# A change to a kernel

A Trainium2 kernel in raw Bass. Each change is traced through the code before it is run; then its result is given, and at the end why.

## The inputs

From the reference program:

~~~python
kernel_name = 'mk_gnn_resnorm_d2_gnn_r8_02f851'
~~~

The reference program's inputs, by name, type and shape:

~~~text
x: float32 [6250, 128]
src: int32 [206250]
dst: int32 [206250]
edge_type_4: int32 [206250]
node_type_3: int32 [6250]
L0_gnn_Wk: float32 [3, 128, 128]
L0_gnn_bk: float32 [3, 128]
L0_gnn_Wq: float32 [3, 128, 128]
L0_gnn_bq: float32 [3, 128]
L0_gnn_Wv: float32 [3, 128, 128]
L0_gnn_bv: float32 [3, 128]
L0_gnn_Wa: float32 [3, 128, 128]
L0_gnn_ba: float32 [3, 128]
L0_gnn_rel_pri: float32 [4, 8]
L0_gnn_rel_att: float32 [4, 8, 16, 16]
L0_gnn_rel_msg: float32 [4, 8, 16, 16]
L0_gnn_skip: float32 [3]
L0_gnn_ln_g: float32 [3, 128]
L0_gnn_ln_b: float32 [3, 128]
L1_gnn_eps: float32 []
L1_gnn_W1: float32 [128, 128]
L1_gnn_b1: float32 [128]
L1_gnn_g1: float32 [128]
L1_gnn_be1: float32 [128]
L1_gnn_W2: float32 [128, 128]
L1_gnn_b2: float32 [128]
L1_gnn_g2: float32 [128]
L1_gnn_be2: float32 [128]
~~~

## The kernel

This version passes the check below. Parts that the changes do not touch are left out, as marked.

~~~python
from contextlib import ExitStack
import concourse.bass as bass
from concourse import mybir
F32 = mybir.dt.float32
BF16 = mybir.dt.bfloat16
F16 = mybir.dt.float16
I32 = mybir.dt.int32
ALU = mybir.AluOpType
ACT = mybir.ActivationFunctionType
AX = mybir.AxisListType
P = 128
HEADS = 8
DK = 16
RELS = 4
TYPES = 3
STEPS = 16
SLOTS = 4
# ... lines 18 to 27 left out
SUMW = P + HEADS
ROWW = P + 2 * HEADS + 1
class Chain:
    def __init__(self, eng, sem):
        self.eng, self.sem, self.base, self.n = eng, sem, 0, 0
    def then(self, ins):
        ins.then_inc(self.sem, 1)
        self.n += 1
        self.eng.wait_ge(self.sem, self.base + self.n)
    def mark(self, ins):
        ins.then_inc(self.sem, 1)
        self.n += 1
    def reach(self):
        self.eng.wait_ge(self.sem, self.base + self.n)
    def enter(self, i, per):
        self.start, self.per = self.base + self.n, per
# ... lines 44 to 47 left out
def gnn_kernel(nc, x, src, dst, edge_type, node_type, Wk, bk, Wq, bq, Wv, bv, Wa, ba, rel_pri, rel_att,
               rel_msg, skip, ln_g, ln_b, eps, W1, b1, g1, be1, W2, b2, g2, be2, out):
    N = x.shape[0]
    E = src.shape[0]
    NB = -(-N // P)
    LASTN = N - (NB - 1) * P
    NT = -(-E // P)
    TAIL = NT * P - E
    SG = -(-(NT + NB - 1) // P)
    S = SG * P
# ... lines 58 to 62 left out
    PADNODE = NB * P - 1
    EC = 7
# ... lines 65 to 71 stand in the diff
    AROUNDS = 4 * -(-(NT + NW - 1) // (4 * STRIDE))
    ASTEPS = AROUNDS * STRIDE
# ... lines 74 to 82 left out
    dst_p = dram("dst_p", (NT, P), I32).ap()
# ... lines 84 to 96 left out
    with ExitStack() as ctx:
        def sb(name, shape, dt=F32):
            return ctx.enter_context(nc.sbuf_tensor(name, shape, dt))[:, :]
        sems = {}
        def sem(name):
            if name not in sems:
                sems[name] = ctx.enter_context(nc.semaphore(name))
            return sems[name]
        psum = ctx.enter_context(nc.psum_tensor("psum", [P, 8 * 512], F32))[:, :]
        bank = [psum[:, i * 512:(i + 1) * 512] for i in range(8)]
# ... lines 107 to 111 left out
        X = sb("X", [P, NB * P])
        acc_s = sb("acc", [P, max(NB * SUMW, NPAD + TYPES * P)])
# ... lines 114 to 121 left out
        hot = part(2 * STEPS * P)
        rows = part(STEPS * ROWW)
        prod = part(2 * 4 * P)
        hotT = part(8 * P).bitcast(BF16)
# ... lines 126 to 129 left out
        ends = part(STEPS * 2 * STEPS + 8)
        listed = part(SLOTS * ROWW)
        att, fwd, seg, shifted = part(P), part(P), part(P), part(P)
# ... lines 133 to 135 left out
        ident = sb("ident", [P, P])
        identb = sb("identb", [P, P], BF16)
        ones1 = sb("ones1", [1, P])
        Wa_s = sb("Wa_s", [P, TYPES * P])
        pri = sb("pri", [P, RELS])
        W12 = sb("W12", [P, 2 * P])
# ... lines 142 to 152 stand in the diff
        step_f = sb("step_f", [P, SG])
        stat = sb("stat", [P, 8 * EC + EC * HEADS])
        pcol = sb("pcol", [P, 1])
        onesb = sb("onesb", [P, 1], BF16)
        tile_last = sb("tile_last", [P, SG], I32)
        chunk_last = sb("chunk_last", [P, 1], I32)
        edge_tile = sb("edge_tile", [P, AG], I32)
        window8 = sb("window8", [P, AG])
        virtual = sb("virtual", [P, AG])
        keyslot = sb("keyslot", [P, ARING])
# ... lines 163 to 200 stand in the diff
        pad_s = prod[:, 0:REC]
# ... lines 202 to 244 left out
        types2_i = Qf[0:TYPES, 0:NPAD].bitcast(I32)
        onehot3b = Qf[0:TYPES, 0:NPAD]
# ... lines 247 to 314 left out
        block = ctx.enter_context(nc.Block())
# ... lines 316 to 321 stand in the diff
                             a.rearrange("(a b) -> a b", a=FULLE)).then_inc(sem("edges_copied"), 16)
            sp.wait_ge(sem("tails_set"), 3)
            for p, t in ((dst_p, tail_d), (src_p, tail_z), (typ_p, tail_z)):
# ... lines 325 to 335 stand in the diff
                with sp.Fori(0, NT) as t:
                    sp.wait_ge(sem("tile_counted"), t + 1)
                    sp.dma_start(edge3[:, 0:1], dst_p[bass.ds(t, 1), :].rearrange("o e -> e o")).then_inc(sem("count_loaded"), 16)
                with sp.Fori(0, NT) as t:
                    sp.wait_ge(sem("tile_free"), t + 1)
                    sp.wait_ge(sem("tile_ranked"), t + 1)
                    for j, a in enumerate((dst_p, src_p, typ_p)):
                        sp.dma_start(edge3[:, j:j + 1], a[bass.ds(t, 1), :].rearrange("o e -> e o")).then_inc(sem("place_loaded"), 16)
                    sp.dma_start(row_i, dst_p[bass.ds(t, 1), :].to_broadcast([P, P])).then_inc(sem("place_loaded"), 16)
                sp.wait_ge(sem("tile_free"), NT + 1)
# ... lines 346 to 353 stand in the diff
            sp.dma_start(tile_last[0:NT - 1 - whole * P, whole:whole + 1],
                         dst_p[whole * P:NT - 1, P - 1:P]).then_inc(sem("plan_moved"), 16)
            sp.dma_start(chunk_last[0:NCHUNK - 1, :],
                         dst_p[CHUNK - 1:(NCHUNK - 1) * CHUNK:CHUNK, P - 1:P]).then_inc(sem("plan_moved"), 16)
            def store_table(b, u):
                sp.wait_ge(sem("tabk_copied"), b + 1)
                sp.sem_inc(sem("taken"), 1)
                sp.wait_ge(sem("tabv_copied"), b + 3)
                sp.sem_inc(sem("taken"), 1)
                sp.dma_start(kvtab.rearrange("(n r) f -> n (r f)", r=RELS)[bass.ds(b * P, P), :],
                             tab_s[u]).then_inc(sem(f"tab_stored{u}"), 16)
            def free_table(u, count):
                sp.wait_ge(sem(f"tab_stored{u}"), 16 * count)
                sp.sem_inc(sem("tab_free"), 1)
            sp.sem_inc(sem("tab_free"), 2)
# ... lines 369 to 373 left out
            free_table(0, NK // 2 + 1)
            sp.wait_ge(sem("blk_made"), 1)
            sp.dma_start(blk_d[0:ROUNDS].rearrange("(g k) s -> g (k s)", g=SG), blkT[:, :]).then_inc(sem("blk_stored"), 16)
            sp.wait_ge(sem("blk_stored"), 16)
# ... lines 378 to 387 stand in the diff
                load_blks(k, u, "blk_loaded")
                sp.dma_start(rec_slot[u], rec_d[bass.ds(k, 1)].rearrange("o e c -> (o e) c")).then_inc(sem(f"rec_loaded{u}"), 16)
                sp.dma_start(reset_slot[u][:, 0:P], reset_d[bass.ds(k * STEPS, STEPS), :].unsqueeze(1)
                             .to_broadcast([STEPS, HEADS, P])).then_inc(sem(f"reset_loaded{u}"), 16)
            for g in range(SG):
                sp.wait_ge(sem("reca_copied"), g + 1)
# ... lines 394 to 408 stand in the diff
            sp.wait_ge(sem("counts_hot"), SG + AG + 3)
# ... lines 410 to 428 left out
            def load_list(lo, hi):
                for j in range(4):
                    of = list_d[j][8:].rearrange("(g i s) c -> s i g c", i=P // 8, s=2)
                    for s_ in range(2):
                        sp.dma_start(pl[2 * j + s_:P:8, lo:hi], of[s_][:, lo:hi]).then_inc(sem("list_loaded"), 16)
# ... lines 434 to 438 left out
            sp.dma_start(types2_i[:, 0:N], node_type.partition_broadcast(TYPES)).then_inc(sem("types_loaded"), 16)
# ... lines 440 to 476 left out
            def store_out(lo, n, cnt):
                sp.dma_start(out[lo * P:(lo + n) * P, :].rearrange("(b p) f -> p b f", p=P),
                             X.rearrange("p (b f) -> p b f", f=P)[:, lo:lo + n, :]).then_inc(sem("out_stored"), 16)
# ... lines 480 to 482 left out
            sp.dma_start(out[NK * P:N, :], X[0:LASTN, NK * P:NB * P]).then_inc(sem("out_stored"), 16)
            sp.wait_ge(sem("out_stored"), 16 * (NB // EC + 1))
        @block.gpsimd
        def _(pool):
            POOL_ = mybir.EngineType.Pool
            made = sem("patterns_made")
            pool.iota(iota_i, [[1, P]], base=0, channel_multiplier=0).then_inc(made, 1)
            pool.iota(misc_i[:, 0:SG], [[P, SG]], base=0, channel_multiplier=1).then_inc(made, 1)
            pool.iota(misc_i[:, SG:SG + 1], [[0, 1]], base=0, channel_multiplier=1).then_inc(made, 1)
# ... lines 492 to 501 left out
                    pool.sem_inc(sem("tile_free"), 1)
            def gather(to, table, idx):
                return pool.indirect_dma_start(to, None, table, bass.IndirectOffsetOnAxis(ap=idx, axis=0))
            pool.wait_ge(sem("tiles_made"), 1)
            for g in range(SG):
                for w, table in ((2, dst_p), (3, src_p), (4, typ_p)):
                    gather(W(w)[:, g * P:(g + 1) * P].bitcast(I32), table,
                           tile_i[:, g:g + 1]).then_inc(sem("rows_gathered"), 16)
            pool.wait_ge(sem("tab_free"), NB + 2)
            pool.wait_ge(sem("reca_copied"), SG)
            pool.wait_ge(sem("recb_copied"), SG)
            pool.wait_ge(sem("rec_stored"), 16)
# ... lines 514 to 527 left out
            pool.iota(mtile_i, [[1, MS]], base=0, channel_multiplier=0).then_inc(made, 1)
            pool.iota(mlast_i, [[1, LG - 1]], base=1, channel_multiplier=0).then_inc(made, 1)
# ... lines 530 to 533 left out
            g_, link = nc.gpsimd, Chain(pool, sem("pool_chain"))
# ... lines 535 to 557 left out
        def _(act):
# ... lines 559 to 586 stand in the diff
                act.wait_ge(sem("xm_turned"), b + 1)
                copy(xmT[u], bank[u][:, 0:384]).then_inc(sem("xmT_copied"), 1)
# ... lines 589 to 617 stand in the diff
                act.wait_ge(sem("hot_turned"), 2 * k + half + 1)
                copy(hotT[:, half * 1024:(half + 1) * 1024], bank[3].bitcast(BF16)).then_inc(sem("hotT_copied"), 1)
# ... lines 620 to 635 left out
            for w, to in ((0, mT), (1, keyT)):
                for c in range(-(-LG // 4)):
                    n = min(LG - 4 * c, 4) * P
                    act.wait_ge(sem("list_turned"), w * (-(-LG // 4)) + c + 1)
                    copy(to[:, c * 512:c * 512 + n], bank[c][0:HEADS, 0:n]).then_inc(sem("list_taken"), 1)
# ... lines 641 to 690 left out
            for m, y in ((0, y1), (1, y2)):
# ... lines 692 to 698 left out
                for lo, hi in CH:
                    act.activation(y[:, lo:hi], y[:, lo:hi], ACT.Relu, bias=stat[:, 3:4],
                                   scale=stat[:, 2:3]).then_inc(sem("relu_done"), 1)
# ... lines 702 to 716 left out
        def _(pe):
            mm, turn = nc.tensor.matmul, nc.tensor.transpose
            PE_ = mybir.EngineType.PE
            pe.wait_ge(sem("descents_counted"), 1)
            mm(bank[0][0:1, 0:1], before_f[:, 0:1], ones_f[:, 0:1], start=True, stop=True).then_inc(sem("descents_summed"), 1)
            pe.wait_ge(sem("order_checked"), 1)
            unsorted = pe.value_load(unsorted_i[:, :])
            with pe.If(unsorted > 0):
                with pe.Fori(0, NT) as t:
                    pe.wait_ge(sem("digits_hot"), t + 1)
                    mm(bank[0][:, 0:NB], one_lo, one_hi, start=True, stop=True).then_inc(sem("count_made"), 1)
                pe.wait_ge(sem("counts_made"), 1)
                mm(bank[0][:, 0:NB], earlier, counts, start=True, stop=True)
                mm(bank[0][:, 128:128 + NB], ones_f, counts, start=True, stop=True).then_inc(sem("prefix_made"), 1)
                with pe.Fori(0, NT) as t:
                    pe.wait_ge(sem("digits2_hot"), t + 1)
                    turn(bank[1][:, 0:P], one_lo, ident).then_inc(sem("lo_turned"), 1)
                    pe.wait_ge(sem("loT_copied"), t + 1)
                    mm(bank[0][:, 0:NB], one_loT, nextp, start=True, stop=True)
                    mm(bank[0][:, 128:128 + NB], one_lo, one_hi, start=True, stop=True).then_inc(sem("base_made"), 1)
            pe.wait_ge(sem("last_made"), 1)
            for c in range(-(-NT // 512)):
                n = min(NT - c * 512, 512)
                mm(bank[c][0:NB, 0:n], ones1[:, 0:NB], last_row[:, c * 512:c * 512 + n],
# ... lines 741 to 788 stand in the diff
                    pe.wait_ge(sem("reca_copied"), g - 1)
                    pe.wait_ge(sem("recb_copied"), g - 1)
                for j, w in enumerate((7, 1, 2, 9)):
                    last = turn(bank[g % 2 * 2][:, j * P:(j + 1) * P], W(w)[:, g * P:(g + 1) * P], ident)
# ... lines 793 to 796 left out
            def turn_hot(k, par, half):
                pe.wait_ge(sem("hot_made"), 4 * k + 2 * half + 2)
# ... lines 799 to 1007 left out
        def _(dve):
            v = nc.vector
# ... lines 1010 to 1040 stand in the diff
            dve.wait_ge(sem("order_checked"), 1)
            unsorted = dve.value_load(unsorted_i[:, :])
# ... lines 1043 to 1050 left out
            with dve.If(unsorted > 0):
# ... lines 1052 to 1072 left out
                with dve.Fori(0, NT) as t:
# ... lines 1074 to 1086 left out
                    then_s(v.tensor_tensor(before_f, bank[0][:, 0:NB], one_hi, ALU.mult))
                    then_s(v.tensor_reduce(base_f, before_f, AX.X, ALU.add))
                    then_s(v.tensor_tensor(base_f, base_f, rank, ALU.add))
                    then_s(v.tensor_copy(place_i, base_f))
# ... lines 1091 to 1096 stand in the diff
            for c in range(-(-NT // 512)):
                n = min(NT - c * 512, 512)
                dve.wait_ge(sem("last_spread"), c + 1)
                last = v.tensor_scalar(below[:, c * 512:c * 512 + n], bank[c][0:NB, 0:n], pcol[0:NB], None, ALU.is_lt)
# ... lines 1101 to 1103 left out
            v.tensor_scalar(diag, ident[0:NB, 0:NB], small[0:NB, 0:1], None, ALU.mult).then_inc(sem("starts_made"), 1)
# ... lines 1105 to 1108 left out
            then(v.tensor_reduce(small[:, SG:2 * SG], passed3, AX.X, ALU.add))
            then(v.tensor_tensor(small[:, 0:SG], step_f, small[:, SG:2 * SG], ALU.subtract))
            then(v.tensor_scalar(small[:, 0:SG], small[:, 0:SG], float(NT - 1), None, ALU.min))
            v.tensor_copy(tile_i, small[:, 0:SG]).then_inc(sem("tiles_made"), 1)
# ... lines 1113 to 1140 stand in the diff
                parts = [Qsplit[:, bass.ds(b * (3 * P) + j * P, P)] for j in range(3)]
                link.mark(v.tensor_scalar(parts[0], q, 0.0, None, ALU.add))
# ... lines 1143 to 1166 stand in the diff
                v.tensor_scalar(w[6], w[3].bitcast(I32), 0.0, None, ALU.add)
                then(v.tensor_scalar(w[7], w[4].bitcast(I32), 0.0, None, ALU.add))
                then(v.scalar_tensor_tensor(w[8], w[6], float(RELS), w[7], ALU.mult, ALU.add))
                then(v.tensor_scalar(w[7], w[5], small[:, bass.ds(2 * SG + g, 1)], None, ALU.subtract))
                then(v.tensor_scalar(w[0], w[7], 0.0, None, ALU.is_ge))
                then(v.scalar_tensor_tensor(w[0], w[7], float(P - 1), w[0], ALU.is_le, ALU.mult))
            def heads_and_ends(g):
# ... lines 1174 to 1182 left out
                then(v.tensor_tensor(w[1], w[1], w[0], ALU.mult))
            def table_loop(first, count, arrays):
                with dve.Fori(0, count) as i:
                    link.enter(i, 8 + (9 if arrays else 0))
# ... lines 1187 to 1202 stand in the diff
            if looped > along:
                table_loop(0, looped - along, False)
            dve.wait_ge(sem("rows_gathered"), 16 * 3 * SG)
# ... lines 1206 to 1226 stand in the diff
                v.tensor_copy(to[:, C_KVROW].bitcast(I32), of[:, 1])
# ... lines 1228 to 1239 left out
            for g in range(SG):
                if g >= 2:
                    dve.wait_ge(sem("counts_used"), g - 1)
                v.tensor_scalar(cmp[g % 2], itw, reach_f[:, g:g + 1], None, ALU.is_ge).then_inc(sem("counts_hot"), 1)
# ... lines 1244 to 1261 left out
            for g in range(AG):
                if g >= 2:
                    dve.wait_ge(sem("counts_used"), SG + g)
                v.tensor_scalar(cmp[g % 2][:, 0:NV], itw[:, 0:NV], wide[:, g:g + 1], None, ALU.is_ge).then_inc(sem("counts_hot"), 1)
            dve.wait_ge(sem("counts_used"), SG + AG)
            v.tensor_scalar(cmp[1][0:NCHUNK - 1, 0:NV], itw[0:NCHUNK - 1, 0:NV], first_f[0:NCHUNK - 1], None,
                            ALU.is_ge).then_inc(sem("counts_hot"), 1)
# ... lines 1269 to 1287 left out
            def one_hot_quad(par, u, q, made):
                key = rec_col(u, C_KEY)[:, 4 * q:4 * q + 4]
                v.tensor_tensor(hot[:, (par * STEPS + 4 * q) * P:(par * STEPS + 4 * q + 4) * P]
                                .rearrange("e (t n) -> e t n", n=P),
                                iota_f.unsqueeze(1).to_broadcast([P, 4, P]), spread(key, P),
                                ALU.is_equal).then_inc(made, 1)
            def one_hot(par, u, made):
# ... lines 1295 to 1301 stand in the diff
            v.memset(ends, 0.0)
            v.memset(hot[:, STEPS * P:2 * STEPS * P], 0.0)
            v.memset(rows, 0.0).then_inc(sem("msg_ready"), 1)
# ... lines 1305 to 1313 left out
            with dve.Fori(0, ROUNDS // SLOTS) as i:
                for u in range(SLOTS):
# ... lines 1316 to 1320 left out
                    def product(q):
                        dve.wait_ge(sem("q_spread"), 4 * k + q + 1)
                        v.tensor_tensor(pr[q % 2].rearrange("e (t c) -> e t c", c=P), kv3[:, 4 * q:4 * q + 4, 0:P],
                                        bank[Q_BANK[q]].rearrange("e (t c) -> e t c", c=P),
                                        ALU.mult).then_inc(sem("q_used"), 1)
                    def head_sums(q):
                        dve.wait_ge(sem("q_used"), 4 * k + q + 1)
                        v.tensor_reduce(att[:, q * 32:q * 32 + 32], pr[q % 2].rearrange("e (a d) -> e a d", d=DK),
                                        AX.X, ALU.add).then_inc(sem("att_made"), 1)
# ... lines 1330 to 1431 left out
            def merge_hot(r, par, j, tiles):
                v.tensor_scalar(hot[:, (par * MERGES + j) * P:(par * MERGES + j + 1) * P], iota_f,
                                mbase[:, bass.ds(r * MERGES + j, 1)], keyf[:, bass.ds(tiles[j], 1)],
                                ALU.add, ALU.is_equal).then_inc(sem("mhot_made"), 1)
# ... lines 1436 to 1451 left out
            dve.wait_ge(sem("macc_done"), MR * MERGES + 1)
# ... lines 1453 to 1459 stand in the diff
                then(last)
# ... lines 1461 to 1486 left out
            def gain_types(i):
                v.tensor_scalar(types_n, onehot3b[:, bass.ds(i * EW, EW)], 0.0, None, ALU.add).then_inc(sem("gains_used"), 1)
# ... lines 1489 to 1531 left out
            for b in range(-(-AG // 4)):
# ... lines 1533 to 1537 left out
                s_ = src_rows[:, b * 512:b * 512 + n]
# ... lines 1539 to 1655 left out
~~~

## The check

Each version is built for the chip and then run in the instruction-level simulator with its race detector on. The run must end, and the outputs must be finite and agree with the reference within bounds. A version can fail by a data race, a semaphore race, a deadlock, NaN or inf, wrong values, a read of memory that it has not written, or a refusal by the build. The simulator fills memory that was never written with NaN and refuses most reads of bytes that still belong to an earlier tile. The race detector takes semaphore waits and drains, with what follows from them, as order. Queue order serves between TensorE's matmuls and transposes, except in the row-tile case below; on another engine it does not order a compute instruction's write after an earlier compute instruction's read, whatever the distance. It also counts as data races, when nothing orders them, two engines on one PSUM bank and 32-partition quadrant, reads included; two matmuls from different row tiles of one tiling mode into one bank and quadrant; and two Pool instructions in which different Q7 cores both read or both write the same 16 partitions, the cores being counted from each operand's start partition. A wait on an engine's compute instruction covers its earlier compute instructions. Most reads of SBUF or PSUM bytes last written under another tensor's name are refused, padding included.

## Change 1, to the kernel above

~~~diff
--- before.py
+++ after.py
@@ -65,7 +65,8 @@
     assert NB % EC == 0 and NB % 2 == 1 and PADNODE >= N and TAIL > 0 and ROUNDS % SLOTS == 0 and SG > 2
     assert 2 * STEPS * SLOTS == P
     NPAD = NB * P
-    NCONST = 49
+    NCONST = 43
+    NLATE = 13
     NW = NPAD // WIN
     WC = NB * WIN
     AG = -(-(NT + NW - 1) // P)
@@ -142,11 +143,10 @@
         bias3 = sb("bias3", [TYPES, 6 * P])
         cols = sb("cols", [P, 8])
         skip_s = sb("skip_s", [P, TYPES])
-        ntype_i = sb("ntype_i", [P, NB], I32)
         ntype_f = sb("ntype_f", [P, NB])
-        tmask = sb("tmask", [P, TYPES * NB])
+        tmask = sb("tmask", [P, TYPES * NB + 1])
         gate = sb("gate", [P, NB])
-        tcol = sb("tcol", [TYPES, 1])
+        split9 = sb("split9", [3 * TYPES, 6])
         small = sb("small", [P, 3 * SG])
         misc_i = sb("misc_i", [P, SG + 1], I32)
         tile_i = sb("tile_i", [P, SG], I32)
@@ -163,38 +163,42 @@
         ungate = sb("ungate", [P, NB])
         def W(i):
             return arena[:, i * S:(i + 1) * S]
-        last_i = W(0)[0:1, 0:NT].bitcast(I32)
+        last_i = W(5)[0:1, 0:NT].bitcast(I32)
         last_b = W(1)[0:1, 0:NT].bitcast(I32)
         last_row = W(2)[0:1, 0:NT]
         passed = W(3)[:, 0:SG * (NB - 1)]
         diag = W(4)[0:NB, 0:NB]
         assert NB <= P and SG * (NB - 1) <= S
-        order_a, order_b = (W(j)[:, 0:NT].bitcast(I32) for j in (0, 1))
+        order_a, order_b = W(0)[:, 0:NT].bitcast(I32), W(1)[:, 0:1].bitcast(I32)
         descents = W(2)[:, 0:NT]
         srt = W(8)
         edge3 = srt[:, 0:3].bitcast(I32)
         digits_i, digits_f, dst_f = srt[:, 3:5].bitcast(I32), srt[:, 5:7], srt[:, 7:8]
         rank, base_f, place_i = srt[:, 8:9], srt[:, 9:10], srt[:, 10:11].bitcast(I32)
         nextp, counts, before_f = W(4)[:, 0:NB], W(5)[:, 0:NB], W(6)[:, 0:NB]
-        one_lo, one_hi, one_loT = W(7)[:, 0:P], acc_s[:, 0:NB], acc_s[:, P:2 * P]
-        row_i, row_f = acc_s[:, 2 * P:3 * P].bitcast(I32), acc_s[:, 3 * P:4 * P]
+        one_lo, one_hi, one_loT = W(7)[:, 0:P], att[:, 0:NB], fwd
+        row_i, row_f = seg.bitcast(I32), shifted
         earlier, later, ones_f = hot[:, 0:P], hot[:, P:2 * P], hot[:, 2 * P:3 * P]
         tail_d = W(9)[0:1, 0:P].bitcast(I32)
         tail_z = W(8)[0:1, 0:P].bitcast(I32)
         blkT = prod[0:SG, P:2 * P].bitcast(I32)
         below = W(6)[0:NB, 0:NT]
-        types_i = acc_s[0:TYPES, 0:NPAD].bitcast(I32)
-        onehot3 = acc_s[0:TYPES, 0:NPAD]
+        types_i = acc_s[0:3 * TYPES, 0:NPAD].bitcast(I32)
+        tcol, third = split9[:, 0:1], [split9[:, 1 + j:2 + j] for j in range(3)]
         acc = acc_s[:, 0:NB * SUMW]
         NK = NB - 1
-        xm = [hot[:, u * 384:(u + 1) * 384] for u in range(2)]
+        diagm = [hot[:, u * 384:(u + 1) * 384] for u in range(2)]
         xmT = [hot[:, 768 + u * 384:768 + (u + 1) * 384] for u in range(2)]
         kvT = [hot[:, 1536 + u * 256:1536 + (u + 1) * 256] for u in range(2)]
         tab_s = [rows[:, u * 1024:(u + 1) * 1024] for u in range(2)]
         rest = prod[:, 0:P]
-        relk, relv = hot[:, 2048:2048 + 512], hot[:, 2560:2560 + 512]
+        relk, relv = hot[:, 2048:2048 + P], hot[:, 2048 + P:2048 + 2 * P]
         Wk_s, Wv_s = hot[:, 3072:3072 + 384], hot[:, 3456:3456 + 384]
         Wq_s = acc_s[:, NPAD:NPAD + TYPES * P]
+        types9 = [hotT[0:3 * TYPES, u * P:(u + 1) * P] for u in range(2)]
+        bias9 = ends[0:3 * TYPES, 0:3 * P // 2].bitcast(BF16)
+        b9, b9_rest, b9_h, b9_m, b9_l = (rows[0:3 * TYPES, j * 384:(j + 1) * 384] for j in range(5))
+        typerow_i, typerow_f = rows[0:NB, 1920:1920 + P].bitcast(I32), rows[0:NB, 1920 + P:1920 + 2 * P]
         types_s = hotT.bitcast(F32)[0:TYPES, 0:EC * P]
         RECS = 4
         rec_s = [hot[:, u * 8 * REC:(u + 1) * 8 * REC] for u in range(RECS)]
@@ -316,6 +320,11 @@
         @block.sync
         def _(sp):
             SP_ = mybir.EngineType.SP
+            sp.wait_ge(sem("order_tail"), 1)
+            sp.dma_start(order_a[0:P - 1, :], dst[0:(P - 1) * NT].rearrange("(p j) -> p j", j=NT)).then_inc(sem("order_loaded"), 16)
+            sp.dma_start(order_a[P - 1:P, 0:NT - TAIL], dst[(P - 1) * NT:E].unsqueeze(0)).then_inc(sem("order_loaded"), 16)
+            sp.dma_start(order_b[0:P - 1, :], dst[NT:(P - 1) * NT + 1:NT].unsqueeze(1)).then_inc(sem("order_loaded"), 16)
+            sp.dma_start(last_i[:, 0:NT - 1], dst[P - 1:(NT - 1) * P:P].unsqueeze(0)).then_inc(sem("last_loaded"), 16)
             for name, a, p in (("dst", dst, dst_p), ("src", src, src_p), ("typ", edge_type, typ_p)):
                 flat = p.rearrange("t e -> (t e)")
                 sp.dma_start(flat[0:E].rearrange("(a b) -> a b", a=FULLE),
@@ -325,11 +334,12 @@
                 flat = p.rearrange("t e -> (t e)")
                 sp.dma_start(flat[E:NT * P].unsqueeze(0), t[:, 0:TAIL]).then_inc(sem("edges_copied"), 16)
             sp.dma_start(blk_d[ROUNDS:ROUNDS + 1], tail_z[:, 0:STEPS]).then_inc(sem("edges_copied"), 16)
+            sp.wait_ge(sem("zeroed"), 2)
+            sp.dma_start(types_i[:, 0:N], node_type.partition_broadcast(3 * TYPES)).then_inc(sem("consts_loaded"), 16)
+            for part_ in range(3):
+                for j, b in enumerate((bk, bv, bq)):
+                    sp.dma_start(b9[part_ * TYPES:(part_ + 1) * TYPES, j * P:(j + 1) * P], b).then_inc(sem("consts_loaded"), 16)
             sp.wait_ge(sem("edges_copied"), 112)
-            flat = dst_p.rearrange("t e -> (t e)")
-            sp.dma_start(order_a, flat.rearrange("(p j) -> p j", p=P)).then_inc(sem("order_loaded"), 16)
-            sp.dma_start(order_b[0:P - 1, :], flat[1:1 + (P - 1) * NT].rearrange("(p j) -> p j", j=NT)).then_inc(sem("order_loaded"), 16)
-            sp.dma_start(order_b[P - 1:P, 0:NT - 1], flat[1 + (P - 1) * NT:NT * P].unsqueeze(0)).then_inc(sem("order_loaded"), 16)
             sp.wait_ge(sem("order_checked"), 1)
             unsorted = sp.value_load(unsorted_i[:, :])
             with sp.If(unsorted > 0):
@@ -346,8 +356,8 @@
                 for j, a in enumerate((dst_p, src_p, typ_p)):
                     sp.dma_start(a, sorted_d[:, j:j + 1].rearrange("(t e) o -> t (e o)", e=P)).then_inc(sem("sorted_back"), 16)
                 sp.wait_ge(sem("sorted_back"), 48)
-            sp.dma_start(last_i, dst_p[:, P - 1:P].rearrange("t o -> o t")).then_inc(sem("last_loaded"), 16)
-            sp.dma_start(types_i[:, 0:N], node_type.partition_broadcast(TYPES)).then_inc(sem("consts_loaded"), 16)
+                sp.wait_ge(sem("last_loaded"), 16)
+                sp.dma_start(last_i, dst_p[:, P - 1:P].rearrange("t o -> o t")).then_inc(sem("last_sorted"), 16)
             whole = (NT - 1) // P
             sp.dma_start(tile_last[:, 0:whole],
                          dst_p[0:whole * P, P - 1:P].rearrange("(g p) o -> p (g o)", p=P)).then_inc(sem("plan_moved"), 16)
@@ -378,10 +388,6 @@
             sp.wait_ge(sem("arrays_made"), 1)
             sp.dma_start(reset_d.rearrange("(g s) e -> s g e", s=P),
                          W(4).rearrange("s (g e) -> s g e", g=SG)).then_inc(sem("rec_stored"), 16)
-            sp.sem_inc(sem("recs_free"), RECS)
-            def free_records(g):
-                sp.wait_ge(sem(f"rec_stored{g % RECS}"), 16 * (g // RECS + 1))
-                sp.sem_inc(sem("recs_free"), 1)
             def load_blks(k, u, loaded):
                 sp.dma_start(blk_slot[u], blk_d[bass.ds(k, 1), :]).then_inc(sem(f"{loaded}{u}"), 16)
             def load_round(k, u):
@@ -394,15 +400,13 @@
                 sp.wait_ge(sem("recb_copied"), g + 1)
                 sp.dma_start(rec_d[g * 8:(g + 1) * 8].rearrange("k e c -> e k c"),
                              rec_s[g % RECS].rearrange("e (k c) -> e k c", c=REC)).then_inc(sem(f"rec_stored{g % RECS}"), 16)
-                if g >= 2:
-                    free_records(g - 2)
                 if g == 2:
                     sp.wait_ge(sem("rec_stored"), 16)
+                    sp.wait_ge(sem("rec_stored0"), 16)
                     sp.wait_ge(sem("zeroed"), 3)
-                    for u in range(SLOTS):
-                        load_round(u, u)
-            for g in range(max(SG - 2, 0), SG):
-                free_records(g)
+                    load_round(0, 0)
+            for u in range(1, SLOTS):
+                load_round(u, u)
             sp.wait_ge(sem("pad_set"), 1)
             sp.dma_start(rec_d[ROUNDS], pad_s).then_inc(sem("rec_stored"), 16)
             sp.wait_ge(sem("rec_stored"), 32)
@@ -559,28 +563,32 @@
             def copy(to, of, **kw):
                 return act.activation(to, of, ACT.Copy, **kw)
             cst = sem("consts_loaded")
-            for s_, w in ((Wk_s, Wk), (Wq_s, Wq), (Wv_s, Wv), (Wa_s, Wa)):
+            half = NK // 2 * P
+            X3 = X.rearrange("p (b f) -> p b f", f=P)
+            act.dma_start(X3[:, 0:NK // 2, :], x[0:half, :].rearrange("(b p) f -> p b f", p=P)).then_inc(cst, 16)
+            for s_, w in ((Wk_s, Wk), (Wv_s, Wv), (Wq_s, Wq)):
                 act.dma_start(s_.rearrange("i (t o) -> i t o", t=TYPES), w.rearrange("t i o -> i t o")).then_inc(cst, 16)
-            for j, b in enumerate((bk, bv, bq, ba, ln_g, ln_b)):
-                act.dma_start(bias3[:, j * P:(j + 1) * P], b).then_inc(cst, 16)
-            act.dma_start(W12[:, 0:P], W1).then_inc(cst, 16)
-            act.dma_start(W12[:, P:2 * P], W2).then_inc(cst, 16)
-            for j, b in enumerate((b1, g1, be1, b2, g2, be2)):
-                act.dma_start(cols[:, j:j + 1], b.unsqueeze(1)).then_inc(cst, 16)
-            act.dma_start(cols[:, 6:7], eps.partition_broadcast(P)).then_inc(cst, 16)
+            act.wait_ge(sem("zeroed"), 1)
+            act.dma_start(typerow_i[0:NK, :], node_type[0:NK * P].rearrange("(b p) -> b p", p=P)).then_inc(cst, 16)
+            act.dma_start(typerow_i[NK:NB, 0:LASTN], node_type[NK * P:N].unsqueeze(0)).then_inc(cst, 16)
             act.dma_start(skip_s, skip.partition_broadcast(P)).then_inc(cst, 16)
-            act.wait_ge(sem("zeroed"), 1)
             for h in range(HEADS):
                 for s_, r in ((relk, rel_att), (relv, rel_msg)):
-                    act.dma_start(s_.rearrange("p (r f) -> p r f", r=RELS)[h * DK:(h + 1) * DK, :, h * DK:(h + 1) * DK],
+                    act.dma_start(s_.rearrange("p (r c f) -> p r c f", r=RELS, c=2)[h * DK:(h + 1) * DK, :, h % 2, :],
                                  r[:, h].rearrange("r d f -> d r f")).then_inc(cst, 16)
                 act.dma_start(pri[h * DK:(h + 1) * DK, :], rel_pri[:, h].partition_broadcast(DK)).then_inc(cst, 16)
             act.wait_ge(sem("zeroed"), 2)
-            act.dma_start(X[:, 0:NK * P].rearrange("p (b f) -> p b f", f=P),
-                         x[0:NK * P, :].rearrange("(b p) f -> p b f", p=P)).then_inc(cst, 16)
+            act.dma_start(X3[:, NK // 2:NK, :], x[half:NK * P, :].rearrange("(b p) f -> p b f", p=P)).then_inc(cst, 16)
             act.dma_start(X[0:LASTN, NK * P:NB * P], x[NK * P:N, :]).then_inc(cst, 16)
-            act.dma_start(ntype_i[:, 0:NK], node_type[0:NK * P].rearrange("(b p) -> p b", p=P)).then_inc(cst, 16)
-            act.dma_start(ntype_i[0:LASTN, NK:NB], node_type[NK * P:N].unsqueeze(1)).then_inc(cst, 16)
+            late = sem("late_loaded")
+            act.dma_start(Wa_s.rearrange("i (t o) -> i t o", t=TYPES), Wa.rearrange("t i o -> i t o")).then_inc(late, 16)
+            for j, b in enumerate((ba, ln_g, ln_b)):
+                act.dma_start(bias3[:, (3 + j) * P:(4 + j) * P], b).then_inc(late, 16)
+            act.dma_start(W12[:, 0:P], W1).then_inc(late, 16)
+            act.dma_start(W12[:, P:2 * P], W2).then_inc(late, 16)
+            for j, b in enumerate((b1, g1, be1, b2, g2, be2)):
+                act.dma_start(cols[:, j:j + 1], b.unsqueeze(1)).then_inc(late, 16)
+            act.dma_start(cols[:, 6:7], eps.partition_broadcast(P)).then_inc(late, 16)
             act.wait_ge(sem("consts_loaded"), 16 * NCONST)
             act.activation(skip_s, skip_s, ACT.Sigmoid).then_inc(sem("skip_gated"), 1)
             def copy_xmT(b, u):
@@ -589,29 +597,42 @@
             def copy_kvT(b, u):
                 act.wait_ge(sem("qkv_made"), b + 1)
                 copy(kvT[u], bank[2 + u][:, 0:256]).then_inc(sem("kvT_copied"), 1)
-            def copy_tabk(b, u):
+            def mask_diagonal(b, u):
+                for t in range(TYPES):
+                    last = copy(diagm[u][:, t * P:(t + 1) * P], ident, scale=tmask[:, bass.ds(t * NB + b, 1)])
+                last.then_inc(sem("xm_made"), 1)
+            def copy_tab(b, u):
                 act.wait_ge(sem("tab_made"), b + 1)
                 act.wait_ge(sem("tab_free"), b + 1)
-                copy(tab_s[u].rearrange("p (r c) -> p r c", r=RELS)[:, :, 0:P],
-                     bank[4 + u].rearrange("p (r c) -> p r c", r=RELS)).then_inc(sem("tabk_copied"), 1)
+                for j, made in ((0, "tabk_copied"), (1, "tabv_copied")):
+                    copy(tab_s[u].rearrange("p (r c q f) -> p r c q f", r=RELS, c=2, q=4)[:, :, j],
+                         bank[4 + 2 * j + u].rearrange("p (q r f) -> p r q f", q=4, r=RELS)).then_inc(sem(made), 1)
+            act.wait_ge(sem("masks_made"), 1)
+            mask_diagonal(0, 0)
+            mask_diagonal(1, 1)
             copy_xmT(0, 0)
+            mask_diagonal(2, 0)
             copy_xmT(1, 1)
+            mask_diagonal(3, 1)
             copy_kvT(0, 0)
             with act.Fori(0, NK // 2 - 1) as i:
                 for u in range(2):
                     b = 2 * i + u
                     copy_kvT(b + 1, 1 - u)
                     copy_xmT(b + 2, u)
-                    copy_tabk(b, u)
+                    mask_diagonal(b + 4, u)
+                    copy_tab(b, u)
             copy_kvT(NK - 1, 1)
             copy_xmT(NK, 0)
-            copy_tabk(NK - 2, 0)
+            copy_tab(NK - 2, 0)
             copy_kvT(NK, 0)
-            copy_tabk(NK - 1, 1)
-            copy_tabk(NK, 0)
+            copy_tab(NK - 1, 1)
+            copy_tab(NK, 0)
+            act.wait_ge(sem("late_loaded"), 16 * NLATE)
             for g in range(SG):
                 act.wait_ge(sem("reca_turned"), g + 1)
-                act.wait_ge(sem("recs_free"), g + 1)
+                if g >= RECS:
+                    act.wait_ge(sem(f"rec_stored{g % RECS}"), 16 * (g // RECS))
                 copy(rec_s[g % RECS].rearrange("e (k c s) -> e c k s", c=7, s=STEPS)[:, C_KEY:C_HEAD + 1],
                      bank[g % 2 * 2].rearrange("e (c k s) -> e c k s", c=4, s=STEPS)).then_inc(sem("reca_copied"), 1)
             def copy_hotT(k, half):
@@ -741,48 +762,45 @@
                    start=True, stop=True).then_inc(sem("last_spread"), 1)
             pe.wait_ge(sem("starts_made"), 1)
             mm(bank[4][:, 0:NB], ones_f[0:NB, :], diag, start=True, stop=True).then_inc(sem("starts_spread"), 1)
+            pe.wait_ge(sem("typerow_made"), 1)
+            turn(bank[5][:, 0:NB], typerow_f, ident[0:NB, 0:NB]).then_inc(sem("typerow_turned"), 1)
             def turn_xm(b, u):
                 pe.wait_ge(sem("xm_made"), b + 1)
-                for t in range(TYPES):
-                    last = turn(bank[u][:, t * P:(t + 1) * P], xm[u][:, t * P:(t + 1) * P], ident)
-                last.then_inc(sem("xm_turned"), 1)
+                mm(bank[u][:, 0:384], X[:, b * P:(b + 1) * P], diagm[u], start=True, stop=True).then_inc(sem("xm_turned"), 1)
             def make_qkv(b, u):
                 pe.wait_ge(sem("q_split"), b + 1)
                 pe.wait_ge(sem("xmT_copied"), b + 1)
-                hot3 = types_s[:, u * P:(u + 1) * P]
                 for j, w in enumerate((Wk_s, Wv_s)):
                     o = bank[2 + u][:, j * P:(j + 1) * P]
                     for t in range(TYPES):
                         mm(o, w[:, t * P:(t + 1) * P], xmT[u][:, t * P:(t + 1) * P], start=(t == 0), stop=False)
-                    mm(o, bias3[:, j * P:(j + 1) * P], hot3, start=False, stop=True)
+                    mm(o, bias9[:, j * P:(j + 1) * P], types9[u], start=False, stop=True)
                 o = bank[2 + u][:, 2 * P:3 * P]
                 for t in range(TYPES):
                     mm(o, xmT[u][:, t * P:(t + 1) * P], Wq_s[:, t * P:(t + 1) * P], start=(t == 0), stop=False)
-                mm(o, hot3, bias3[:, 2 * P:3 * P], start=False, stop=True).then_inc(sem("qkv_made"), 1)
+                mm(o, types9[u], bias9[:, 2 * P:3 * P], start=False, stop=True).then_inc(sem("qkv_made"), 1)
             def make_tab(b, u):
                 pe.wait_ge(sem("tabv_copied"), b + 1)
                 pe.wait_ge(sem("kvT_copied"), b + 1)
-                mm(bank[4 + u], kvT[u][:, 0:P], relk, start=True, stop=True)
-                mm(bank[6 + u], kvT[u][:, P:2 * P], relv, start=True, stop=True).then_inc(sem("tab_made"), 1)
+                for j, rel in ((0, relk), (1, relv)):
+                    for q in range(4):
+                        last = mm(bank[4 + 2 * j + u][:, q * P:(q + 1) * P], kvT[u][32 * q:32 * q + 32, j * P:(j + 1) * P],
+                                  rel[32 * q:32 * q + 32, :], start=True, stop=True, tile_position=(32 * q, 0))
+                last.then_inc(sem("tab_made"), 1)
             pe.wait_ge(sem("consts_loaded"), 16 * NCONST)
             pe.wait_ge(sem("masks_made"), 1)
             turn_xm(0, 0)
             turn_xm(1, 1)
             make_qkv(0, 0)
-            with pe.Fori(0, NK // 2 - 1) as i:
-                for u in range(2):
-                    b = 2 * i + u
-                    make_qkv(b + 1, 1 - u)
-                    turn_xm(b + 2, u)
-                    make_tab(b, u)
-            make_qkv(NK - 1, 1)
-            turn_xm(NK, 0)
-            make_tab(NK - 2, 0)
-            make_qkv(NK, 0)
-            make_tab(NK - 1, 1)
-            make_tab(NK, 0)
+            for b in range(NB):
+                if b + 1 < NB:
+                    make_qkv(b + 1, (b + 1) % 2)
+                if b + 2 < NB:
+                    turn_xm(b + 2, b % 2)
+                make_tab(b, b % 2)
+            pe.wait_ge(sem("late_loaded"), 16 * NLATE)
             pe.wait_ge(sem("arrays_made"), 1)
-            pe.wait_ge(sem("tabk_copied"), NB)
+            pe.wait_ge(sem("tabv_copied"), NB + 2)
             turn(bank[4][0:SG, 0:P], small[:, SG:2 * SG], ident).then_inc(sem("blk_turned"), 1)
             for g in range(SG):
                 if g >= 2:
@@ -1010,31 +1028,39 @@
             link = Chain(dve, sem("dve_chain"))
             then = link.then
             DVE_ = mybir.EngineType.DVE
+            v.memset(order_a[P - 32:P, NT - TAIL:NT], PADNODE).then_inc(sem("order_tail"), 1)
             v.memset(tail_d, PADNODE).then_inc(sem("tails_set"), 1)
             v.memset(tail_z, 0).then_inc(sem("tails_set"), 1)
-            v.memset(chunk_last, 0)
+            v.memset(relk, 0.0)
+            v.memset(relv, 0.0)
+            v.memset(typerow_i, 0).then_inc(sem("zeroed"), 1)
+            v.memset(X[:, NK * P:NB * P], 0.0)
+            if NPAD > N:
+                v.memset(types_i[:, N:NPAD], 0)
+            v.memset(chunk_last, 0).then_inc(sem("zeroed"), 1)
             v.memset(tile_last, 1 << 19).then_inc(sem("tails_set"), 1)
             v.memset(onesb, 1.0)
-            v.memset(relk, 0.0)
-            v.memset(relv, 0.0).then_inc(sem("zeroed"), 1)
-            v.memset(X[:, NK * P:NB * P], 0.0)
-            v.memset(ntype_i, 0)
-            v.memset(types_i, 0).then_inc(sem("zeroed"), 1)
+            v.memset(last_i[:, NT - 1:NT], PADNODE)
             v.memset(resets, 0.0).then_inc(sem("zeroed"), 1)
+            v.memset(tmask[:, TYPES * NB:TYPES * NB + 1], 0.0)
             v.memset(ones1, 1.0)
             dve.wait_ge(sem("patterns_made"), 3)
             v.tensor_copy(iota_f, iota_i)
             v.tensor_copy(step_f, misc_i[:, 0:SG])
-            v.tensor_copy(tcol, misc_i[0:TYPES, SG:SG + 1])
             then(v.tensor_copy(pcol, misc_i[:, SG:SG + 1]))
+            p9, part9 = pcol[0:3 * TYPES], split9[:, 4:5]
+            then(v.tensor_scalar(part9, p9, float(TYPES), None, ALU.is_ge))
+            then(v.scalar_tensor_tensor(part9, p9, float(2 * TYPES), part9, ALU.is_ge, ALU.add))
+            v.scalar_tensor_tensor(tcol, part9, -float(TYPES), p9, ALU.mult, ALU.add)
+            for j in range(3):
+                v.tensor_scalar(third[j], part9, float(j), None, ALU.is_equal)
             v.tensor_scalar(identb, iota_f, pcol, None, ALU.is_equal)
             then(v.tensor_scalar(ident, iota_f, pcol, None, ALU.is_equal))
             v.memset(ones_f, 1.0)
             dve.wait_ge(sem("order_loaded"), 48)
-            then(v.tensor_tensor(descents[:, 0:NT - 1], order_a[:, 0:NT - 1], order_b[:, 0:NT - 1], ALU.is_gt))
-            then(v.memset(descents[:, NT - 1:NT], 0.0))
-            then(v.tensor_tensor(descents[0:P - 1, NT - 1:NT], order_a[0:P - 1, NT - 1:NT], order_b[0:P - 1, NT - 1:NT],
-                                 ALU.is_gt))
+            v.memset(descents[:, NT - 1:NT], 0.0)
+            then(v.tensor_tensor(descents[:, 0:NT - 1], order_a[:, 0:NT - 1], order_a[:, 1:NT], ALU.is_gt))
+            then(v.tensor_tensor(descents[0:P - 1, NT - 1:NT], order_a[0:P - 1, NT - 1:NT], order_b[0:P - 1, :], ALU.is_gt))
             v.tensor_reduce(before_f[:, 0:1], descents, AX.X, ALU.add).then_inc(sem("descents_counted"), 1)
             dve.wait_ge(sem("descents_summed"), 1)
             v.tensor_copy(unsorted_i, bank[0][0:1, 0:1]).then_inc(sem("order_checked"), 1)
@@ -1091,6 +1117,7 @@
                     then_s(v.tensor_tensor(nextp, nextp, bank[0][:, 128:128 + NB], ALU.add))
                     dve.sem_inc(sem("tile_ranked"), 1)
                 srt_link.leave(NT)
+                dve.wait_ge(sem("last_sorted"), 16)
             dve.wait_ge(sem("last_loaded"), 16)
             then(v.tensor_scalar(last_b, last_i, 7, None, ALU.arith_shift_right))
             v.tensor_copy(last_row, last_b).then_inc(sem("last_made"), 1)
@@ -1113,28 +1140,26 @@
             then(v.tensor_tensor(small[:, SG:2 * SG], step_f, small[:, 0:SG], ALU.subtract))
             then(v.tensor_scalar(small[:, 2 * SG:3 * SG], small[:, SG:2 * SG], float(P), None, ALU.mult))
             dve.wait_ge(sem("consts_loaded"), 16 * NCONST)
-            then(v.tensor_copy(ntype_f, ntype_i))
+            v.tensor_copy(typerow_f, typerow_i).then_inc(sem("typerow_made"), 1)
+            for r in range(RELS):
+                v.tensor_scalar(relk[:, r * 32:r * 32 + 32], relk[:, r * 32:r * 32 + 32], pri[:, r:r + 1],
+                                DK ** -0.5, ALU.mult, ALU.mult)
+            dve.wait_ge(sem("typerow_turned"), 1)
+            then(v.tensor_copy(ntype_f, bank[5][:, 0:NB]))
             for t in range(TYPES):
-                then(v.tensor_scalar(tmask[:, t * NB:(t + 1) * NB], ntype_f, float(t), None, ALU.is_equal))
-            then(v.tensor_scalar(onehot3, types_i, tcol, None, ALU.is_equal))
-            for r in range(RELS):
-                v.tensor_scalar(relk[:, r * P:(r + 1) * P], relk[:, r * P:(r + 1) * P], pri[:, r:r + 1],
-                                DK ** -0.5, ALU.mult, ALU.mult)
-            then(v.tensor_scalar(cols[:, 7:8], cols[:, 6:7], 1.0, None, ALU.add))
+                last = v.tensor_scalar(tmask[:, t * NB:(t + 1) * NB], ntype_f, float(t), None, ALU.is_equal)
+            then(last)
             dve.sem_inc(sem("masks_made"), 1)
-            dve.wait_ge(sem("skip_gated"), 1)
-            then(v.tensor_scalar(gate, tmask[:, 0:NB], skip_s[:, 0:1], None, ALU.mult))
-            for t in range(1, TYPES):
-                then(v.scalar_tensor_tensor(gate, tmask[:, t * NB:(t + 1) * NB], skip_s[:, t:t + 1], gate,
-                                            ALU.mult, ALU.add))
-            then(v.tensor_scalar(ungate, gate, -1.0, 1.0, ALU.mult, ALU.add))
-            def mask_type(b, u, t):
-                ins = v.tensor_scalar(xm[u][:, t * P:(t + 1) * P], X[:, bass.ds(b * P, P)],
-                                      tmask[:, bass.ds(t * NB + b, 1)], None, ALU.mult)
-                if t == TYPES - 1:
-                    ins.then_inc(sem("xm_made"), 1)
+            big_, mid_, low_ = (a.bitcast(BF16)[:, 0:384] for a in (b9_h, b9_m, b9_l))
+            then(v.tensor_copy(big_, b9))
+            then(v.tensor_tensor(b9_rest, b9, big_, ALU.subtract))
+            then(v.tensor_copy(mid_, b9_rest))
+            then(v.tensor_tensor(low_, b9_rest, mid_, ALU.subtract))
+            then(v.tensor_scalar(bias9, big_, third[0], None, ALU.mult))
+            then(v.scalar_tensor_tensor(bias9, mid_, third[1], bias9, ALU.mult, ALU.add))
+            then(v.scalar_tensor_tensor(bias9, low_, third[2], bias9, ALU.mult, ALU.add))
             def node_types(b, u):
-                v.tensor_scalar(types_s[:, u * P:(u + 1) * P], onehot3[:, bass.ds(b * P, P)], 0.0, None, ALU.add)
+                return v.tensor_scalar(types9[u], types_i[:, bass.ds(b * P, P)], tcol, None, ALU.is_equal)
             def split_q(b, u, ahead):
                 dve.wait_ge(sem("kvT_copied"), b + 1)
                 q = bank[2 + u][:, 2 * P:3 * P]
@@ -1143,24 +1168,10 @@
                 if ahead is not None:
                     node_types(ahead, u)
                 link.reach()
-                link.mark(v.tensor_tensor(rest, q, parts[0], ALU.subtract))
-                if ahead is not None:
-                    mask_type(ahead, u, 0)
-                link.reach()
-                link.mark(v.tensor_scalar(parts[1], rest, 0.0, None, ALU.add))
-                if ahead is not None:
-                    mask_type(ahead, u, 1)
-                link.reach()
-                link.mark(v.tensor_tensor(parts[2], rest, parts[1], ALU.subtract))
-                if ahead is not None:
-                    mask_type(ahead, u, 2)
-                link.reach()
+                then(v.tensor_tensor(rest, q, parts[0], ALU.subtract))
+                then(v.tensor_scalar(parts[1], rest, 0.0, None, ALU.add))
+                then(v.tensor_tensor(parts[2], rest, parts[1], ALU.subtract))
                 dve.sem_inc(sem("q_split"), 1)
-            def copy_tabv(b, u):
-                dve.wait_ge(sem("tab_made"), b + 1)
-                dve.wait_ge(sem("tab_free"), b + 1)
-                v.tensor_copy(tab_s[u].rearrange("p (r c) -> p r c", r=RELS)[:, :, P:2 * P],
-                              bank[6 + u].rearrange("p (r c) -> p r c", r=RELS)).then_inc(sem("tabv_copied"), 1)
             def ids_and_keys(g):
                 w = [W(j)[:, bass.ds(g * P, P)] for j in range(10)]
                 v.tensor_scalar(w[5], w[2].bitcast(I32), 0.0, None, ALU.add)
@@ -1187,16 +1198,20 @@
                     for u in range(2):
                         b = 2 * (i + first) + u
                         split_q(b + 1, 1 - u, b + 3)
-                        copy_tabv(b, u)
                         if arrays:
                             (ids_and_keys, heads_and_ends)[u](i)
                 link.leave(count)
+            for b in range(2):
+                last = node_types(b, b)
+            then(last)
             dve.sem_inc(sem("q_split"), 2)
             dve.sem_inc(sem("tabv_copied"), 2)
-            for b in range(2):
-                node_types(b, b)
-                for t in range(TYPES):
-                    mask_type(b, b, t)
+            dve.wait_ge(sem("skip_gated"), 1)
+            then(v.tensor_scalar(gate, tmask[:, 0:NB], skip_s[:, 0:1], None, ALU.mult))
+            for t in range(1, TYPES):
+                then(v.scalar_tensor_tensor(gate, tmask[:, t * NB:(t + 1) * NB], skip_s[:, t:t + 1], gate,
+                                            ALU.mult, ALU.add))
+            then(v.tensor_scalar(ungate, gate, -1.0, 1.0, ALU.mult, ALU.add))
             split_q(0, 0, 2)
             looped = NK // 2 - 1
             along = min(SG, looped)
@@ -1206,21 +1221,21 @@
             then(v.memset(W(9).rearrange("s (g e) -> s g e", e=P)[:, :, 0:1], 1.0))
             table_loop(looped - along, along, True)
             split_q(NK - 1, 1, None)
-            copy_tabv(NK - 2, 0)
             split_q(NK, 0, None)
-            copy_tabv(NK - 1, 1)
-            copy_tabv(NK, 0)
             for g in range(along, SG):
                 ids_and_keys(g)
                 heads_and_ends(g)
             dve.sem_inc(sem("arrays_made"), 1)
+            dve.wait_ge(sem("late_loaded"), 16 * NLATE)
+            then(v.tensor_scalar(cols[:, 7:8], cols[:, 6:7], 1.0, None, ALU.add))
             then(v.memset(pad_s, -1.0))
             dve.sem_inc(sem("pad_set"), 1)
             dve.wait_ge(sem("blk_turned"), 1)
             v.tensor_scalar(blkT, bank[4][0:SG, 0:P], float(NB - 1), None, ALU.min).then_inc(sem("blk_made"), 1)
             for g in range(SG):
                 dve.wait_ge(sem("recb_turned"), g + 1)
-                dve.wait_ge(sem("recs_free"), g + 1)
+                if g >= RECS:
+                    dve.wait_ge(sem(f"rec_stored{g % RECS}"), 16 * (g // RECS))
                 to = rec_s[g % RECS].rearrange("e (k c s) -> e c k s", c=7, s=STEPS)
                 of = bank[g % 2 * 2 + 1][:, 0:3 * P].rearrange("e (c k s) -> e c k s", c=3, s=STEPS)
                 v.tensor_copy(to[:, C_HEADKEY], of[:, 0])
@@ -1295,7 +1310,8 @@
                 for q in range(4):
                     one_hot_quad(par, u, q, made)
             dve.wait_ge(sem("rec_loaded0"), 16)
-            dve.wait_ge(sem("recs_free"), RECS + SG)
+            for u in range(RECS):
+                dve.wait_ge(sem(f"rec_stored{u}"), 16 * len(range(u, SG, RECS)))
             dve.wait_ge(sem("rec_stored"), 32)
             dve.wait_ge(sem("acc_done"), RING)
             one_hot(0, 0, sem("hot_made"))
@@ -1453,7 +1469,7 @@
             dve.wait_ge(sem("types_loaded"), 16)
             if NPAD > N:
                 then(v.memset(types2_i[:, N:NPAD], 0))
-            then(v.tensor_scalar(onehot3b, types2_i, tcol, None, ALU.is_equal))
+            then(v.tensor_scalar(onehot3b, types2_i, tcol[0:TYPES], None, ALU.is_equal))
             def layer_norm(to, a, count):
                 for b in range(EC):
                     last = v.bn_stats(stat[:, 6 * b:6 * b + 6], a[:, b])
~~~

### Trace

1. The diff, in order.
- Constants: NCONST 49→43, new NLATE = 13.
- Tensors: `ntype_i` goes, `tmask` gains a column, `split9` replaces `tcol`.
- Views: `last_i` to W(5), `order_b` to one column, sort scratch from `acc_s` to `att/fwd/seg/shifted`, `types_i` on 9 partitions, `diagm`, 128-wide `relk/relv`, `types9`, `bias9`, `b9*`, `typerow_*`.
- SP: order and last loads straight from `dst`, early `types_i` and `b9` loads, `last_sorted`, `recs_free` dropped.
- ACT: reordered loads, `late_loaded`, `mask_diagonal`, `copy_tab` for both halves, `rec_stored{u}` waits.
- PE: typerow transpose into bank 5, diagonal matmul, bf16 bias matmuls, `make_tab` in four 32-row pieces per bank, static loop, late wait.
- DVE: new memsets, `split9` arithmetic, order check, masks, bias split, shorter `split_q`, no `copy_tabv`, `rec_stored` waits, `tcol[0:TYPES]`.

2. Load counts. `consts_loaded` on ACT: x half 1, weights 3, typerow 2, skip 1, heads 8×3 = 24, x half 1, x tail 1, total 33. SP adds types 1 and 3×3 biases = 10. The sum is 43. `late_loaded`: Wa 1, biases 3, W1/W2 2, cols 6, eps 1 = 13. Both match; consumers wait for full totals, so mixed completions are harmless.

3. Is the order check fed everywhere? `order_a[P - 32:P, NT - TAIL:NT]` is set, then SP waits `order_tail` before its loads overwrite rows 96 to 126. Row 127 receives NT−TAIL values and keeps the pad. `order_b` receives dst[NT], dst[2NT], ..., dst[127·NT]: 127 values, and only rows 0:P−1 are read. The last column of `descents` is memset before a chained instruction, whose wait covers it before the overwrite. Closed.

4. `last_i`: `dst[P - 1:(NT - 1) * P:P]` gives NT−1 values; column NT−1 is memset to PADNODE. DVE waits `last_loaded` before the shift. In the sort branch `counts = W(5)[:, 0:NB]` shares row 0 with the early load, and no printed wait on `last_loaded` precedes its write. The writing lines are left out, and whether the drawn edges take the branch is not shown. This remains a possible fault only.

5. Zeroing. `relk`, `relv` and `typerow_i` precede zeroed = 1, which ACT waits for. The X tail and types pad precede zeroed = 2, which ACT and SP wait for. `typerow_i` is columns 1920:2048 and `typerow_f` 2048:2176 of `rows`, 16×145 = 2320 wide; `b9` parts end at 1920. `bias9` needs 192 of 520 words of `ends`. All fit.

6. Are `rows` and `hot` reused too early? `tab_s` overlaps `b9`, but `copy_tab(0)` needs `tab_made`, hence `make_qkv(0)`, hence `q_split` ≥ 1, incremented only after the bias split and the chained `node_types`. `diagm[0]` covers `ones_f`; ACT writes after `masks_made`, and DVE has by then waited `typerow_turned`, a PE instruction after the `ones_f` matmuls. Closed.

7. Masks: `mm(bank[u][:, 0:384], X block, diagm[u])` gives X transposed with masked nodes. `mask_diagonal(b + 4, u)` follows `copy_xmT(b + 2, u)`, which waited for `xm_turned` = b+3, so the diagonal's reader is done. Its last loop trip has b = NK−3, so column t·NB+NB; for t = 2 that is 3·NB, the added zero column.

8. Bias values: big, mid and low bf16 parts are selected by exclusive thirds, and `types9` is 1 where the type matches in each third, so the matmul sums the three parts. Nine partitions agree on both operands. Closed.

9. Table handshake. `make_tab(b)` waits `tabv_copied` ≥ b+1. DVE gives 2; ACT's copies 0..b−2 give b−1 more, so bank 4+u and 6+u are drained before reuse. First ACT increment needs `tab_made`, which needs DVE's 2. `copy_kvT(b+1)` comes after `copy_tab(b−1)` waited on `tab_made`, so `kvT` is free.

10. Table layout. Heads 2q and 2q+1 fill partitions 32q:32q+32; `relk` columns are (r c f) = 4·2·16. Each piece writes columns q·128 of its bank as (q r 32), and `copy_tab` reorders to (r, q, 32) inside the 256-wide relation rows. The values are right in principle.

11. Are the pieces of `make_tab` ordered? The lines are `for q in range(4):` / `mm(bank[4 + 2 * j + u][:, q * P:(q + 1) * P], kvT[u][32 * q:32 * q + 32, ...], rel[32 * q:32 * q + 32, :], ..., tile_position=(32 * q, 0))`. At b = 0, u = 0, j = 0: q = 0 runs on row tile 0 and writes bank 4 columns 0:128; q = 1 runs on row tile 32 and writes bank 4 columns 128:256; q = 2 and 3 follow likewise. Each has 128 output partitions, so all four quadrants are shared.

12. Does anything separate them? Only the last matmul carries an increment, and no PE wait stands between q and q+1. Could disjoint columns save it? The Trainium skill's PSUM page states that different row tiles may not access one bank at once, that software must order them, and that two such writes into one bank × quadrant raise the collision error. Its TensorE page has row-tiled matmuls on different row groups running concurrently. The check also withholds queue order across row tiles. So the pair q = 0, q = 1 is unordered in bank 4; bank 6 repeats it, and every b repeats both. The former code used full 128-row matmuls there.

13. Remaining places. The `rec_stored{u}` waits for g ≥ RECS ask 16·(g//RECS), the completed store of that slot; the final waits count `len(range(u, SG, RECS))`. Rounds are loaded after their stores: round 0 waits `rec_stored0`, and rounds 1 to 3, loaded behind that wait on SP, need nothing more than group 0. `gate` is formed after `skip_gated`. `cols[:, 7:8]` waits for `late_loaded`. No further fault.

14. Weighing: step 4 is conditional on input. Step 11 is met in the first `make_tab` on any schedule: legal operands for the build, finite values, but row-tile writes into one bank and quadrant without order. The forecast is a data race in PSUM.

Verdict before the run: it fails with a data race (chance of passing: 14 in 100).

### Result

The version failed with a data race.

~~~text
RaceCondition: Single-core race (core 0)
READ(dst_p) without proper synchronization with prior op WRITE(dst_p) that updates edges_copied to 16, but this READ only waited on edges_copied >= 0. Both are SDMA packets (numbered per (queue, engine) ring, over the whole run, in the order their producers registered them): prior is packets on HWDGE queue of SP (qSPDynamicHW) engines 0,1,2,3,4,5,6,7,8,9,10,11,12,13,14 (#4 on engine 0); current is packet #0 on SWDGE queue 0 (qPoolDynamic) engine 0: different DMA queues, and nothing but a waited semaphore orders packets across queues. Remedy: wait the earlier DMA's semaphore before issuing the  [cut]
Prior Instruction I-57 :  SP DMACopy out=[dt.int32@dst_p_set:[[13750, 15], [1, 13750]]] in=[dt.int32@in_dst_set:[[13750, 15], [1, 13750]]] queue=qSPDynamicHW mode=Copy oob_is_err=True cce_op=AluOpType.bypass single_packet=False ant_dge_precooked=False  update:S[edges_copied]+=16
Current Instruction I-820 :  PL DMACopy out=[dt.int32@arena_set+3328:[[16640, 128], [1, 128]]] in=[dt.int32@dst_p_set:[[128, 1612], [1, 128]], dt.int32@tile_i_set:[[13, 128], [1, 1]], R[Pool_last_index_818]] queue=qPoolDynamic mode=Copy oob_is_err=True cce_op=AluOpType.bypass single_packet=False ant_dge_precooked=False  update:S[rows_gathered]+=16
~~~

## Trying a fix

The message is cut in its remedy. Pool's I-820 gathers from `dst_p` into `arena_set`, having waited for `edges_copied` >= 0 only; the prior write is SP's I-57, copying `dst` into `dst_p` and raising that semaphore to 16. Formerly `order_a` was loaded from `dst_p` after SP's wait for 112, so `order_loaded`, DVE and `tiles_made` carried that order to Pool. The new `order_a` and `last_i` loads read `dst` itself; on the sorted path the chain no longer includes the copies. Pool must wait for all seven copies, 7 * 16 = 112, before gathering `dst_p`, `src_p` and `typ_p`; waiting there keeps the early order check. Step 11's separate PSUM fault lies later in the run: each row-tile pair must finish before the next writes banks 4 + u and 6 + u.

~~~diff
--- before.py
+++ after.py
@@ -508,4 +508,5 @@
                 return pool.indirect_dma_start(to, None, table, bass.IndirectOffsetOnAxis(ap=idx, axis=0))
             pool.wait_ge(sem("tiles_made"), 1)
+            pool.wait_ge(sem("edges_copied"), 112)
             for g in range(SG):
                 for w, table in ((2, dst_p), (3, src_p), (4, typ_p)):
@@ -783,8 +784,11 @@
                 pe.wait_ge(sem("tabv_copied"), b + 1)
                 pe.wait_ge(sem("kvT_copied"), b + 1)
-                for j, rel in ((0, relk), (1, relv)):
-                    for q in range(4):
+                for q in range(4):
+                    for j, rel in ((0, relk), (1, relv)):
                         last = mm(bank[4 + 2 * j + u][:, q * P:(q + 1) * P], kvT[u][32 * q:32 * q + 32, j * P:(j + 1) * P],
                                   rel[32 * q:32 * q + 32, :], start=True, stop=True, tile_position=(32 * q, 0))
+                    if q < 3:
+                        last.then_inc(sem("typerow_turned"), 1)
+                        pe.wait_ge(sem("typerow_turned"), 3 * b + q + 2)
                 last.then_inc(sem("tab_made"), 1)
             pe.wait_ge(sem("consts_loaded"), 16 * NCONST)
~~~

The count 112 is the full total of `edges_copied`, so all three gathered arrays are covered, and SP's copies do not depend on Pool. In `make_tab`, `typerow_turned` stands at 1 after the transpose; DVE's wait for it precedes `masks_made`, so later increments are ordered after that wait, and `3 * b + q + 2` matches. No semaphore is added. Left-out lines may have leaned on the old order, and much of the run after the gather is untested. Chance of passing: 68 in 100.

The patched version passed the check.

The run confirms that the gathers' new wait removes the reported race; nothing was run on a chip. It does not test the waits in `make_tab` by themselves. By the code, the Pool wait cures the race, and the waits in `make_tab` separate row tiles that share a bank.

## Why change 1 failed

The rule comes from the message and from the Trainium skill's DMA page: across queues, as here from SP's to Pool's, only a waited completion semaphore orders a Pool DMA that reads bytes after an earlier SP DMA that writes them. Before the change SP issued the order and `last_i` loads after its wait for 112, so their completion implied the copies' and Pool inherited it. The change issues them from `dst` ahead of that wait. A chip could therefore gather stale indices, though the long work between may hide it (not run).

The trace in hindsight. The outcome was forecast by another cause: steps 11 and 12 rested on PSUM row tiles, while the run stopped at the gather. Step 4 followed `last_i` to "DVE waits `last_loaded`" but did not ask what order the old load from `dst_p` had carried to Pool.

Step 13 is false: "No further fault." The gathers follow only `tiles_made`, which on the sorted path no longer implies that the copies are complete.

The row-tile fault was not reported by any run. It stands in the failing code; the patched version does not have it, since PE waits on `typerow_turned` between one row tile's pair of matmuls and the next.

Step 4's doubt about `counts` on W(5) rested on left-out lines and stays open; no printed line of the patch touches it.

To carry over. When a load is redirected from a staged copy to the original input and so moves ahead of the wait for that copy, list every later reader of the staged copy that was ordered through that load. For each one, find the wait that still orders it after the copy, whether its own or one carried to it by other semaphores.
